# A change to a kernel

A Trainium2 kernel in raw Bass. Each change is traced through the code before it is run; then its result is given, and at the end why.

## The inputs

The reference program's inputs, by name, type and shape:

~~~text
L0_attn_x: float32 [4, 256, 256]
L0_attn_q_kernel: float32 [16, 256, 128]
L0_attn_kv_kernel: float32 [2, 8, 256, 128]
L0_attn_out_kernel: float32 [16, 128, 256]
L0_attn_q_norm_scale: float32 [128]
L0_attn_k_norm_scale: float32 [128]
L0_ffn_w_gate: float32 [256, 1024]
L0_ffn_w_up: float32 [256, 1024]
L0_ffn_w_down: float32 [1024, 256]
L1_attn_W_K: float32 [16, 128, 256]
L1_attn_W_Q: float32 [16, 128, 256]
L1_attn_W_V: float32 [16, 128, 256]
L1_attn_W_O: float32 [256, 2048]
L1_ffn_W1: float32 [1024, 256]
L1_ffn_W2: float32 [256, 1024]
L1_ffn_W3: float32 [1024, 256]
~~~

## The kernel

This version passes the check below. Parts that the changes do not touch are left out, as marked.

~~~python
from contextlib import ExitStack
import concourse.bass as bass
from concourse import mybir
F32 = mybir.dt.float32
F32R = mybir.dt.float32r
U8, U16 = mybir.dt.uint8, mybir.dt.uint16
ALU = mybir.AluOpType
ACT = mybir.ActivationFunctionType
AX_X = mybir.AxisListType.X
P = 128
D = 256
NC = D // P
TOK = 1024
TILES = TOK // P
DH = 128
PAIRS = 8
UNITS = 8 * PAIRS
HID = 1024
LN_EPS = 1e-5
RMS_EPS = 1e-6
ATTN_SCALE = 0.08838834764831845
ROPE_BASE = 10000.0
HIGH = 3.0e38
MASKED = -1.0e30
WA = (1024, 1536)
WA_FFN = 2048
WB = 512
WB_FFN = 1024
FIRST_SLOT, LOOP_FROM, LOOP_STEP, LOOPS, LAST_SLOT = -5, 11, 16, 3, 70
FIRST_TAIL = UNITS - 8 + 7
TAIL_SLOT = UNITS - 4
SECOND_OUTPUT_FROM, SECOND_OUTPUT_TQ = UNITS - 10, UNITS - 6
HI_HI, HI_LO, LO_HI = (0, 0), (0, 1), (1, 0)
PASSES = (HI_HI, HI_LO, LO_HI)
def live(it, c):
    return it is not None or 0 <= c < UNITS
def need(eng, sem, it, c, per=1):
    if it is not None:
        eng.wait_ge(sem, it * (LOOP_STEP * per) + max(c, 1))
    elif c > 0:
        eng.wait_ge(sem, c)
def need_pairs(eng, sem, it, c, per_pair):
    if it is not None:
        eng.wait_ge(sem, it * (2 * per_pair) + c)
    elif c > 0:
        eng.wait_ge(sem, c)
def build(nc, x_in, wa, wax, wb, wdown0, w2t, consts, scales, out):
    with ExitStack() as ctx:
        def sb(name, shape, dt=F32):
            return ctx.enter_context(nc.sbuf_tensor(name, shape, dt))
        def sem(name):
            return ctx.enter_context(nc.semaphore(name))
        bank = [ctx.enter_context(nc.psum_tensor(f"bank{i}", [P, 512], F32)) for i in range(8)]
        S_BANK, PJ_BANK, TQ_BANK, PT_BANK, O_BANK, OP_BANK = 0, 2, 4, 5, 6, 7
        x = sb("x", [P, TILES, D])
        xT = [sb("xT_hi", [P, NC, TOK], F32R), sb("xT_lo", [P, NC, TOK], F32R)]
        xn = sb("xn", [P, 4, D])
        raw_a = sb("raw_a", [P, 2, 1536])
        raw_b = sb("raw_b", [P, 2, WB_FFN])
        a_w = [[sb(f"a_{part}{s}", [P, WA_FFN], F32R) for part in ("hi", "lo")] for s in range(2)]
        b_w = [[sb(f"b_{part}{s}", [P, WB_FFN], F32R) for part in ("hi", "lo")] for s in range(2)]
        qk = sb("qk", [P, 4, TOK])
        v = sb("v", [P, 2, TILES, 2 * DH])
        enc = [sb("enc_hi", [P, 2, TOK], F32R), sb("enc_lo", [P, 2, TOK], F32R)]
# ... lines 65 to 90 left out
        gate = sb("gate", [P, 2, 512])
# ... lines 92 to 108 left out
        ln = {n: sem("ln_" + n) for n in ("stats", "mv", "ve", "r", "xn", "turned", "hi", "lo")}
# ... lines 110 to 112 left out
        at = [{n: sem(f"L{L}_{n}") for n in names} for L in range(2)]
        raw_as = [[sem(f"L{L}_raw_a{s}") for s in range(2)] for L in range(2)]
        raw_bs = [[sem(f"L{L}_raw_b{s}") for s in range(2)] for L in range(2)]
        fnames = ("whi", "w", "gate", "up", "silu", "h", "abs", "cmp", "hs", "hi", "lo", "whi2", "w2", "down", "xadd")
        ff = [{n: sem(f"F{f}_{n}") for n in fnames} for f in range(2)]
# ... lines 118 to 128 left out
        POOL_PIECES = 4
        def pieces_until(f, last):
            return max(i + 1 for i, p in enumerate(pieces[f]) if p[0] == last)
# ... lines 132 to 137 left out
        def ln_dve_bn(dve, st, t):
            nc.vector.bn_stats(ln_stats[:, t % 4, :], x[:, t, :]).then_inc(ln["stats"], 1)
        def ln_dve_aggr(dve, st, t):
            dve.wait_ge(ln["stats"], 8 * st + t + 1)
            nc.vector.bn_aggr(ln_mv[:, t, :], ln_stats[:, t % 4, :]).then_inc(ln["mv"], 1)
        def ln_dve_ve(dve, st, t):
            dve.wait_ge(ln["mv"], 8 * st + t + 1)
            nc.vector.tensor_scalar(ln_ve[:, t:t + 1], ln_mv[:, t, 1:2], LN_EPS, None, ALU.add).then_inc(ln["ve"], 1)
# ... lines 146 to 149 left out
        def ln_pool(pool, st, t):
            i = 8 * st + t
            pool.wait_ge(ln["ve"], i + 1)
            nc.gpsimd.tensor_tensor(ln_r[:, t:t + 1], ln_ve[:, t:t + 1], neg_half[:, 0:1], ALU.pow).then_inc(ln["r"], 1)
        def ln_dve_scale(dve, st, t):
            i = 8 * st + t
            dve.wait_ge(ln["r"], i + 1)
            if i >= 4:
                dve.wait_ge(ln["turned"], i - 3)
            nc.vector.tensor_scalar(xn[:, t % 4, :], x[:, t, :], ln_mv[:, t, 0:1], ln_r[:, t:t + 1],
                                    ALU.subtract, ALU.mult).then_inc(ln["xn"], 1)
        def ln_pe(pe, st, t, bk):
            i = 8 * st + t
            pe.wait_ge(ln["xn"], i + 1)
            for c in range(NC):
                mm = pe.transpose(bank[bk][:, c * P:(c + 1) * P], xn[:, t % 4, c * P:(c + 1) * P], ident)
            mm.then_inc(ln["turned"], 1)
        def ln_act(act, st, t, bk):
            i = 8 * st + t
            act.wait_ge(ln["turned"], i + 1)
            src = bank[bk][:, 0:D].rearrange("p (c t) -> p c t", c=NC)
            nc.scalar.copy(xT[0][:, :, t * P:(t + 1) * P], src).then_inc(ln["hi"], 1)
        def ln_dve_lo(dve, st, t, bk):
            i = 8 * st + t
            dve.wait_ge(ln["hi"], i + 1)
            src = bank[bk][:, 0:D].rearrange("p (c t) -> p c t", c=NC)
            nc.vector.tensor_tensor(xT[1][:, :, t * P:(t + 1) * P], src, xT[0][:, :, t * P:(t + 1) * P].bitcast(F32),
                                    ALU.subtract).then_inc(ln["lo"], 1)
        def output_bank(m):
            if m < SECOND_OUTPUT_FROM or m % 2:
                return bank[OP_BANK]
            return bank[TQ_BANK if m >= SECOND_OUTPUT_TQ else PJ_BANK]
        def pe_scores(pe, L, it, c):
            s = at[L]
            if live(it, c):
                u = c % 8
                b, hh = u // 2, u % 2
                need(pe, s["max"], it, 2 * c - 2, 2)
                if L == 0:
                    need(pe, s["tqev"], it, c - hh + 2)
                    q, k = hh, 2
                else:
                    need(pe, s["qkev"], it, c - u + 4 * (b // 2) + 2 * hh + 2)
                    q, k = 2 * hh, 2 * hh + 1
                ps = bank[S_BANK + c % 2]
                t0 = b * D
                pe.matmul(ps[:, 0:128], qk[:, q, t0:t0 + 128], qk[:, k, t0:t0 + 128], start=True, stop=True)
                pe.matmul(ps[:, 128:384], qk[:, q, t0 + 128:t0 + 256], qk[:, k, t0:t0 + 256],
                          start=True, stop=True).then_inc(s["scores"], 1)
        def pe_slot(pe, L, it, c):
            s = at[L]
            pe_scores(pe, L, it, c if c < TAIL_SLOT else c + 1)
            m = c + 5
            if live(it, m):
                t, slot = m % 8, (m // 8) % 2
                if t == 0:
                    if it is None and m == 0:
                        pe.wait_ge(s["a0"], 1 if L == 0 else 4)
                    else:
                        need_pairs(pe, s["a"], it, 4 * (m // 8), 4)
                if it is None and m < 8:
                    ready = m + 1 if L == 0 else 4 * (m // 4 + 1)
                    pe.wait_ge(ln["lo"], 16 * L + ready)
                ps = bank[PJ_BANK + m % 2]
                if L == 0:
# ... lines 215 to 218 left out
                else:
                    half, w = t // 4, t % 4
                    need(pe, s["qkev"], it, m - 1)
                    for i, (g, (l, r)) in enumerate([(g, p) for g in range(NC) for p in PASSES]):
                        mm = pe.matmul(ps[:, :], a_w[slot][l][:, g * 768 + w * P:g * 768 + (w + 1) * P],
                                       xT[r][:, g, half * 512:(half + 1) * 512], start=i == 0, stop=i == 5)
                mm.then_inc(s["proj"], 1)
            m = c - 6
            if live(it, m):
                t, slot = m % 8, (m // 8) % 2
                need(pe, s["elo"], it, m - t % 2 + 2)
                if t == 0:
                    need_pairs(pe, s["b"], it, 4 * (m // 8 + 1), 4)
                if m == SECOND_OUTPUT_FROM:
                    pe.wait_ge(s["rot" if L == 0 else "qkev"], UNITS - 1)
                elif m == SECOND_OUTPUT_TQ:
                    pe.wait_ge(s["tqev" if L == 0 else "vev"], UNITS)
                elif m > SECOND_OUTPUT_FROM:
                    pe.wait_ge(s["opadd"], m - 1)
                else:
                    need(pe, s["opadd"], it, m)
                for i, (h, (l, r)) in enumerate([(h, p) for h in range(2) for p in PASSES]):
                    mm = pe.matmul(output_bank(m)[:, 0:D], enc[l][:, h, t * P:(t + 1) * P],
                                   b_w[slot][r][:, h * D:(h + 1) * D], start=i == 0, stop=i == 5)
                mm.then_inc(s["op"], 1)
            if L == 1:
                m = c + 5
                if live(it, m):
                    t, slot = m % 8, (m // 8) % 2
                    if it is None and m < 8:
                        pe.wait_ge(ln["lo"], 16 + 4 * (m // 4 + 1))
                    need(pe, s["vev"], it, m)
                    for i, (g, (l, r)) in enumerate([(g, p) for g in range(NC) for p in PASSES]):
                        mm = pe.matmul(bank[TQ_BANK][:, 0:D], xT[l][:, g, t * P:(t + 1) * P],
                                       a_w[slot][r][:, g * 768 + 512:(g + 1) * 768], start=i == 0, stop=i == 5)
                    mm.then_inc(s["vproj"], 1)
            m = c - 2
            if live(it, m):
# ... lines 257 to 343 left out
        def dve_residual(dve, L, it, c):
            s, m = at[L], c - 7
            if live(it, m):
                need(dve, s["op"], it, m + 1)
                nc.vector.tensor_tensor(x[:, m % 8, :], output_bank(m)[:, 0:D], x[:, m % 8, :], ALU.add).then_inc(s["opadd"], 1)
        def dve_enc_lo(dve, L, it, c):
            s, m = at[L], c - 4
            if live(it, m):
                w = m % 8
                need(dve, s["ehi"], it, m + 1)
                dst = slice((w // 2) * D, (w // 2 + 1) * D)
                nc.vector.tensor_tensor(enc[1][:, w % 2, dst], bank[O_BANK][:, 0:D], enc[0][:, w % 2, dst].bitcast(F32),
                                        ALU.subtract).then_inc(s["elo"], 1)
# ... lines 357 to 407 left out
        def split(hi, lo, src, eng, s_hi, wait, s_lo):
            nc.gpsimd.tensor_tensor(hi, src, zero[:, 0:1].broadcast_to(list(src.shape)), ALU.add).then_inc(s_hi, 1)
            wait()
            nc.gpsimd.tensor_tensor(lo, src, hi.bitcast(F32), ALU.subtract).then_inc(s_lo, 1)
        def pool_slot(pool, L, it, c):
            s = at[L]
            if L == 0:
                m = c + 3
                if live(it, m):
# ... lines 417 to 421 left out
                    nc.gpsimd.tensor_tensor(rot_a[:, m % 2, :], rot_a[:, m % 2, :], rot_b[:, m % 2, :],
                                            ALU.add).then_inc(s["radd"], 1)
                    need(pool, s["radd"], it, m + 1)
                    need(pool, s["rp"], it, m + 1)
                    nc.gpsimd.tensor_tensor(rot_a[:, m % 2, 256:384], rot_a[:, m % 2, 256:384],
                                            rms_r[:, t, 2:3].broadcast_to([P, DH]), ALU.mult).then_inc(s["roped"], 1)
            m = c + 5
            if (it is not None or (8 if L == 0 else 0) <= m < 64) and m % 2 == 0:
                pair, part = m // 8 + 1, m % 8 // 2
                w, slot = WA[L] // 4, pair % 2
                if part == 0:
                    need_pairs(pool, raw_as[L][slot], it, 16 * (pair // 2 + 1), 8)
                    need(pool, s["proj"], it, 8 * (pair - 1))
                    if L == 1:
                        need(pool, s["vproj"], it, 8 * (pair - 1))
                    if L == 1 and it is None and pair == 1:
                        pool.wait_ge(ff[0]["up"], 16)
                cs = slice(part * w, (part + 1) * w)
                done = 4 * (pair - 1) + part + 1
                split(a_w[slot][0][:, cs], a_w[slot][1][:, cs], raw_a[:, slot, cs], pool, s["ahi"],
                      lambda: need_pairs(pool, s["ahi"], it, done, 4), s["a"])
            m = c - 6
            if (it is not None or -8 <= m < 56) and m % 2 == 0:
                pair, part = m // 8 + 1, m % 8 // 2
                w, slot = WB // 4, pair % 2
                if part == 0:
                    need_pairs(pool, raw_bs[L][slot], it, 16 * (pair // 2 + 1), 8)
                    need(pool, s["op"], it, 8 * (pair - 1))
                cs = slice(part * w, (part + 1) * w)
                done = 4 * pair + part + 1
                split(b_w[slot][0][:, cs], b_w[slot][1][:, cs], raw_b[:, slot, cs], pool, s["bhi"],
                      lambda: need_pairs(pool, s["bhi"], it, done, 4), s["b"])
        def slots(eng, L, body, head, tail):
            for c in range(FIRST_SLOT, LOOP_FROM):
                body(eng, L, None, c)
                head(c)
            with eng.Fori(0, LOOPS) as it:
                for j in range(LOOP_STEP):
                    body(eng, L, it, LOOP_FROM + j)
            for c in range(LOOP_FROM + LOOP_STEP * LOOPS, LAST_SLOT + 1):
                body(eng, L, None, c)
                tail(c - FIRST_TAIL)
        def pe_gate_up(pe, f, k, tiles=range(4)):
            s, L = ff[f], at[f]
            th, t = k // 2, k % 2
            base = 16 * f + 8
            for j in tiles:
                i = 4 * k + j
                r = i % 3
                if j == 0:
                    pe.wait_ge(ln["lo"], base + 4 * (th + 1))
                    if k < 2:
                        if k == 0:
                            pe.wait_ge(L["a"], 32)
                        if t == 1:
                            need_pieces(pe, f, "a9")
                        need_pieces(pe, f, "x0" if t == 0 else "x1")
                if i >= 3:
                    pe.wait_ge(s["silu"], i - 2)
                    pe.wait_ge(s["h"], i - 2)
                elif i == 0:
                    pe.wait_ge(L["max"], 2 * UNITS)
                    if f == 1:
                        pe.wait_ge(s_hadev, 4)
                elif i == 1:
                    pe.wait_ge(L["rot" if f == 0 else "qkev"], UNITS)
                else:
                    pe.wait_ge(L["ptev"], UNITS)
                    pe.wait_ge(ln["lo"], base + 4)
                for up in range(2):
                    ps = bank[2 * r + up]
                    for q, (g, (l, rr)) in enumerate([(g, p) for g in range(NC) for p in PASSES]):
                        c0 = g * HID + up * 512 + j * P
                        mm = pe.matmul(ps[:, :], a_w[t][l][:, c0:c0 + P], xT[rr][:, g, th * 512:(th + 1) * 512],
                                       start=q == 0, stop=q == 5)
                    mm.then_inc(s["up" if up else "gate"], 1)
                if k == 0:
                    for tile in ((4,), (5, 6), (7,), ())[j]:
                        if tile == 4:
                            pe.wait_ge(L["elo"], UNITS)
                        elif tile == 5:
                            pe.wait_ge(L["opadd"], UNITS)
                        else:
                            pe.wait_ge(ln["lo"], base + tile - 1)
                        ln_pe(pe, 2 * f + 1, tile, 6 + tile % 2)
        def hidden(f, k, j):
            return hid_late[k - 2][:, j, :] if f == 0 and k >= 2 else hid[:, k % 2, j, :]
        def pe_down(pe, f, k, tiles=range(4)):
            s, L = ff[f], at[f]
            t = k % 2
            for tt in tiles:
                d = 4 * k + tt
                if tt == 0:
                    if f == 0:
                        pe.wait_ge(s["hs"], 4 * k + 4)
                        if k < 2:
                            pe.wait_ge(raw_bs[0][t], 16 * 5)
                    else:
                        pe.wait_ge(s["hi"], 4 * k + 4)
                        pe.wait_ge(s["lo"], 4 * k + 4)
                        if k < 2:
                            need_pieces(pe, f, f"b{t}")
                if d < 2:
                    pe.wait_ge(ln["lo"], 16 * f + 16)
                if d >= 2:
                    pe.wait_ge(s["xadd"], d - 1)
                if f == 0:
                    for j in range(4):
                        mm = pe.matmul(bank[6 + d % 2][:, 0:D], hidden(0, k, j)[:, tt * P:(tt + 1) * P],
                                       raw_b[:, t, j * D:(j + 1) * D], start=j == 0, stop=j == 3)
                else:
                    for q, (j, (l, r)) in enumerate([(j, p) for j in range(4) for p in PASSES]):
                        mm = pe.matmul(bank[6 + d % 2][:, 0:D], encf[l][:, j, tt * P:(tt + 1) * P],
                                       b_w[t][r][:, j * D:(j + 1) * D], start=q == 0, stop=q == 11)
                mm.then_inc(s["down"], 1)
        def down_bank(f, d):
            return (bank[6], bank[7], *((bank[0], bank[1]) if f == 0 else (bank[2], bank[3])))[d % (2 if d < 12 else 4)]
        def pe_last_down(pe, f):
            s = ff[f]
            pe.wait_ge(s["xadd"], 12)
            pe.wait_ge(s["h"], 16 if f == 0 else 14)
            for tiles in ((0, 1), (2, 3)) if f == 0 else (range(4),):
                for j in range(4):
                    if f == 0:
                        pe.wait_ge(s["hs"], 12 + j + 1)
                    else:
                        pe.wait_ge(s["hi"], 12 + j + 1)
                        pe.wait_ge(s["lo"], 12 + j + 1)
                    for tt in tiles:
                        ps = down_bank(f, 12 + tt)[:, 0:D]
                        if f == 0:
                            mm = pe.matmul(ps, hidden(0, 3, j)[:, tt * P:(tt + 1) * P], raw_b[:, 1, j * D:(j + 1) * D],
                                           start=j == 0, stop=j == 3)
                        else:
                            for q, (l, r) in enumerate(PASSES):
                                mm = pe.matmul(ps, encf[l][:, j, tt * P:(tt + 1) * P], b_w[1][r][:, j * D:(j + 1) * D],
                                               start=j == 0 and q == 0, stop=j == 3 and q == 2)
                        if j == 3:
                            mm.then_inc(s["down"], 1)
        def pe_hadamard(pe, q):
            pe.wait_ge(at[1]["max"], 2 * UNITS)
            pe.wait_ge(s_bf, 6)
            if q >= 2:
                pe.wait_ge(s_hadev, q - 1)
            pe.matmul(bank[S_BANK + q % 2][:, :], had, w2_b[:, 2 * q:2 * q + 2, :].rearrange("p a d -> p (a d)"),
                      start=True, stop=True).then_inc(s_hadmm, 1)
        LN2_BANK = (2, 3, 4, 5, 6, 7, 0, 1)
        def pe_ffn0(pe):
            pe_gate_up(pe, 0, 0)
            pe_gate_up(pe, 0, 1)
            pe_gate_up(pe, 0, 2, (0, 1, 2))
            pe_down(pe, 0, 0)
            pe_gate_up(pe, 0, 2, (3,))
            pe_gate_up(pe, 0, 3, (0, 1))
            pe_down(pe, 0, 1)
            pe_gate_up(pe, 0, 3, (2, 3))
            for t in range(4):
                pe.wait_ge(ff[0]["h"], 14 + t // 2)
                ln_pe(pe, 2, t, LN2_BANK[t])
            pe_down(pe, 0, 2)
        def pe_ffn1(pe):
            pe_gate_up(pe, 1, 0)
            for k in range(1, 4):
                pe_gate_up(pe, 1, k, (0, 1))
                pe_down(pe, 1, k - 1)
                pe_gate_up(pe, 1, k, (2, 3))
            pe_last_down(pe, 1)
        def act_silu(act, f, i):
            s = ff[f]
            act.wait_ge(s["gate"], i + 1)
            if i >= 2:
                act.wait_ge(s["h"], i - 1)
            nc.scalar.activation(gate[:, i % 2, :], bank[2 * (i % 3)][:, :], ACT.Silu).then_inc(s["silu"], 1)
        def act_ln_gate(act, f):
            st = 2 * f + 1
            ln_act(act, st, 4, 6)
            act_silu(act, f, 0)
            ln_act(act, st, 5, 7)
            ln_act(act, st, 6, 6)
            if f == 0:
                act_piece(act, 4)
                act_piece(act, 5)
            act_silu(act, f, 1)
            ln_act(act, st, 7, 7)
            act_silu(act, f, 2)
            act_silu(act, f, 3)
        def act_hi(act, k, tiles=range(4)):
            if k == 0:
                act.wait_ge(at[1]["op"], UNITS)
            else:
                act.wait_ge(ff[1]["down"], 4 * k)
            for j in tiles:
                act.wait_ge(ff[1]["h"], 4 * k + j + 1)
                nc.scalar.copy(encf[0][:, j, :], hid[:, k % 2, j, :]).then_inc(ff[1]["hi"], 1)
        def act_hadamard(act, q):
            act.wait_ge(s_hadmm, q + 1)
            nc.scalar.mul(w2_a[:, 2 * q:2 * q + 2, :].rearrange("p a d -> p (a d)"), bank[S_BANK + q % 2][:, :],
                          float(HID) ** -0.5).then_inc(s_hadev, 1)
# ... lines 620 to 658 left out
        def dve_hidden(dve, f, i):
            s = ff[f]
            k, j = i // 4, i % 4
            dve.wait_ge(s["silu"], i + 1)
            dve.wait_ge(s["up"], i + 1)
            if i == 0:
                dve.wait_ge(at[f]["scores"], UNITS)
            if i == 8 and f == 0:
                dve.wait_ge(at[0]["pv"], UNITS)
            if k >= 2 and f == 1:
                dve.wait_ge(s["hi"], 4 * k - 8 + j + 1)
                dve.wait_ge(s["lo"], 4 * k - 8 + j + 1)
            nc.vector.tensor_tensor(hidden(f, k, j), bank[2 * (i % 3) + 1][:, :], gate[:, i % 2, :],
                                    ALU.mult).then_inc(s["h"], 1)
        def dve_ln_hidden(dve, f):
            st = 2 * f + 1
            ln_dve_scale(dve, st, 7)
            ln_dve_lo(dve, st, 4, 6)
            dve_hidden(dve, f, 0)
            ln_dve_lo(dve, st, 5, 7)
            ln_dve_lo(dve, st, 6, 6)
            if f == 0:
                dve_piece(dve, 4)
                dve_piece(dve, 5)
            dve_hidden(dve, f, 1)
            ln_dve_lo(dve, st, 7, 7)
            dve_hidden(dve, f, 2)
            dve_hidden(dve, f, 3)
        def dve_xadd(dve, f, k, tt):
            s = ff[f]
            d, t = 4 * k + tt, 4 * (k // 2) + tt
            dve.wait_ge(s["down"], d + 1)
            nc.vector.tensor_tensor(x[:, t, :], down_bank(f, d)[:, 0:D], x[:, t, :], ALU.add).then_inc(s["xadd"], 1)
            if f == 0 and k == 1:
                dve.wait_ge(s["xadd"], d + 1)
                ln_dve_stats(dve, 2, t)
# ... lines 695 to 719 left out
        def act_piece(act, n):
            hi, _, source = piece_views(act, 0, n)
            nc.scalar.copy(hi, source).then_inc(ff[0]["whi2"], 1)
        def dve_piece(dve, n):
            hi, lo, source = piece_views(dve, 0, n)
            dve.wait_ge(ff[0]["whi2"], n - POOL_PIECES + 1)
            nc.vector.tensor_tensor(lo, source, hi.bitcast(F32), ALU.subtract).then_inc(ff[0]["w2"], 1)
# ... lines 727 to 774 left out
        def dve_ffn1_lo(dve, k, tiles=range(4)):
# ... lines 776 to 797 left out
        def piece_views(eng, f, n):
            what, ring, slot, col, src, load = pieces[f][n]
            L = at[f]
            if ring == "a":
                eng.wait_ge(raw_as[f][slot], 16 * (load // 2 + 1))
                if what == "a9":
                    eng.wait_ge(L["proj"], UNITS)
                    if f == 1:
                        eng.wait_ge(L["vproj"], UNITS)
                source, dst = raw_a[:, slot, src:src + 512], a_w[slot]
            else:
                eng.wait_ge(L["op"], UNITS - 8 * (1 - slot))
                eng.wait_ge(s_hadev, 4)
                a = 4 * slot + src // D
                source = w2_a[:, a:a + 2, :].rearrange("p a d -> p (a d)")
                dst = b_w[slot]
            return dst[0][:, col:col + 512], dst[1][:, col:col + 512], source
        def pool_piece(pool, f, n):
            hi, lo, source = piece_views(pool, f, n)
            split(hi, lo, source, pool, ff[f]["whi"], lambda: pool.wait_ge(ff[f]["whi"], n + 1), ff[f]["w"])
        def pool_tail(pool, f):
            def tail(t):
                n = t + FIRST_TAIL - (LOOP_FROM + LOOP_STEP * LOOPS) - 1
                if 0 <= n < 4:
                    pool_piece(pool, f, n)
                if t >= 0:
                    ln_pool(pool, 2 * f + 1, t)
            return tail
        def pool_head(c):
            if c == -3:
                for t in range(4, 8):
                    ln_pool(nc.gpsimd, 2, t)
            if c == 1:
                nc.gpsimd.wait_ge(s_w2, 16)
                nc.gpsimd.wait_ge(ff[0]["hs"], 16)
            if 1 <= c <= 6:
                n = c - 1
                src, dst = ((w2_a, w2_b), (w2_b, w2_a))[n // 2 % 2]
                h = 4 >> n // 2
                a = src[:, :, :].rearrange("p (g s h) d -> p g s (h d)", s=2, h=h)
                b = dst[:, :, :].rearrange("p (g s h) d -> p g s (h d)", s=2, h=h)
                if n >= 2:
                    nc.gpsimd.wait_ge(s_bf, 2 * (n // 2))
                nc.gpsimd.tensor_tensor(b[:, :, n % 2, :], a[:, :, 0, :], a[:, :, 1, :],
                                        (ALU.add, ALU.subtract)[n % 2]).then_inc(s_bf, 1)
# ... lines 843 to 869 left out
                def load(it, pair):
                    load_a(it, pair)
                    load_b(it, pair)
# ... lines 873 to 926 left out
        QA = WA[0] // 4
        @block.scalar
        def _(act):
# ... lines 930 to 942 left out
            for L in range(2):
                def head(c):
                    if L == 0 and -4 <= c < 0:
                        ln_act(act, 0, c + 8, 6 + c % 2)
                    elif L == 1 and c == -2:
                        for t in range(4, 8):
                            ln_act(act, 2, t, LN2_BANK[t])
                def tail(t):
                    if 2 <= t < 6:
                        if t == 2:
                            act.wait_ge(at[L]["proj"], UNITS)
                            if L == 1:
                                act.wait_ge(at[L]["vproj"], UNITS)
                        ln_act(act, 2 * L + 1, t - 2, PJ_BANK + t % 2)
                    if L == 1 and 1 <= t < 5:
                        act_hadamard(act, t - 1)
                slots(act, L, act_slot, head, tail)
                (act_ffn0, act_ffn1)[L](act)
        @block.vector
        def _(dve):
# ... lines 963 to 984 left out
            dve.wait_ge(s_tab, 6)
            dve.wait_ge(s_mask, 16)
            for L in range(2):
                def tail(t):
                    st = 2 * L + 1
                    if 0 <= t:
                        dve.wait_ge(at[L]["opadd"], UNITS - 8 + t + 1)
                        ln_dve_bn(dve, st, t)
                    if 1 <= t:
                        ln_dve_scale(dve, st, t - 1)
                    if 0 <= t:
                        ln_dve_aggr(dve, st, t)
                    if 2 <= t < 6:
                        ln_dve_lo(dve, st, t - 2, PJ_BANK + t % 2)
                    if 0 <= t:
                        ln_dve_ve(dve, st, t)
                def head(c):
                    if L == 0 and -4 <= c < 0:
                        if c < -2:
                            ln_dve_scale(dve, 0, c + 10)
                        ln_dve_lo(dve, 0, c + 8, 6 + c % 2)
                    if L == 0 and -3 <= c < 1:
                        cs = slice((c + 3) * QA, (c + 4) * QA)
                        dve.wait_ge(at[0]["ahi"], c + 4)
                        nc.vector.tensor_tensor(a_w[1][1][:, cs], raw_a[:, 1, cs], a_w[1][0][:, cs].bitcast(F32),
                                                ALU.subtract).then_inc(at[0]["a"], 1)
                    if L == 1 and c == -4:
                        dve_count(dve, 3, 1)
                        dve_keep(dve, 3, 0)
                    elif L == 1 and c == -3:
                        dve_keep(dve, 3, 1)
                    elif L == 1 and c == -2:
                        for tt in (0, 2):
                            dve_xadd(dve, 0, 3, tt)
                            dve_xadd(dve, 0, 3, tt + 1)
                            dve.wait_ge(ff[0]["xadd"], 12 + tt + 2)
                            ln_dve_stats(dve, 2, 4 + tt, 5 + tt)
                        for t in range(4, 8):
                            ln_dve_scale(dve, 2, t)
                        for t in range(4, 8):
                            ln_dve_lo(dve, 2, t, LN2_BANK[t])
# ... lines 1026 to 1028 left out
        def _(pe):
# ... lines 1030 to 1032 left out
            for L in range(2):
                def head(c):
                    if L == 0 and -4 <= c < 0:
                        pe.wait_ge(ln["lo"], max(4, c + 7))
                        ln_pe(pe, 0, c + 8, 6 + c % 2)
                    elif L == 1 and c == -3:
                        pe_last_down(pe, 0)
                    elif L == 1 and c == -2:
                        for t in range(4, 8):
                            pe.wait_ge(ff[0]["xadd"], 12 + t - 3)
                            ln_pe(pe, 2, t, LN2_BANK[t])
                def tail(t):
                    if L == 1 and 1 <= t < 5:
                        pe_hadamard(pe, t - 1)
                    if 1 <= t < 5:
                        if t == 1:
                            pe.wait_ge(at[L]["rot" if L == 0 else "qkev"], UNITS)
                            pe.wait_ge(at[L]["opadd"], SECOND_OUTPUT_TQ - 1)
                        elif t >= 3:
                            pe.wait_ge(ln["lo"], 8 * (2 * L + 1) + t - 2)
                        ln_pe(pe, 2 * L + 1, t - 1, PJ_BANK + (t - 1) % 2)
                slots(pe, L, pe_slot, head, tail)
                (pe_ffn0, pe_ffn1)[L](pe)
def shape_constants(np):
    i = np.arange(P)
    ident = np.eye(P, dtype=np.float32)
    had = np.ones((1, 1), np.float32)
    while had.shape[0] < P:
        had = np.block([[had, had], [had, -had]])
    past, window = i[None, :] <= i[:, None], i[None, :] > i[:, None]
    low = np.float32(MASKED)
    tri = np.where(past, np.float32(0), low)
    win = np.where(window, np.float32(0), low)
    mask0 = -np.concatenate([tri, win, tri], 1)
    mask1 = np.concatenate([tri, np.zeros((P, P)), tri], 1)
    frac = np.arange(0, DH, 2, dtype=np.float32) / np.float32(DH)
    timescale = (np.float32(ROPE_BASE) ** frac).astype(np.float32)
    angle = np.arange(2 * P, dtype=np.float32)[:, None] / timescale
    cos, sin = np.cos(angle.astype(np.float64)), np.sin(angle.astype(np.float64))
    cos = np.concatenate([cos, cos], 1).reshape(2, P, DH).transpose(1, 0, 2).reshape(P, 2 * DH)
    sin = np.concatenate([-sin, sin], 1).reshape(2, P, DH).transpose(1, 0, 2).reshape(P, 2 * DH)
    return np.concatenate([ident, had, cos, sin, mask0, mask1], 1).astype(np.float32)
def kernel(**inputs):
# ... lines 1076 to 1079 left out
    def rows(w):
        return w.reshape(NC, P, -1).transpose(1, 0, 2)
# ... lines 1082 to 1086 left out
    def by_four(w):
        return w.reshape(D, 2, P, 4).transpose(0, 1, 3, 2).reshape(D, 2, 4 * P)
# ... lines 1089 to 1106 left out
    d = {n: nc.dram_tensor(f"in_{n}", v.shape, F32, kind="ExternalInput").ap() for n, v in arrays.items()}
    out = nc.dram_tensor("out", (TOK, D), F32, kind="ExternalOutput").ap()
# ... lines 1109 to 1113 left out
~~~

## The check

Each version is built for the chip and then run in the instruction-level simulator with its race detector on. The run must end, and the outputs must be finite and agree with the reference within bounds. A version can fail by a data race, a semaphore race, a deadlock, NaN or inf, wrong values, a read of memory that it has not written, or a refusal by the build. The simulator fills memory that was never written with NaN and refuses most reads of bytes that still belong to an earlier tile.

## Change 1, to the kernel above

~~~diff
--- before.py
+++ after.py
@@ -26,8 +26,8 @@
 WA_FFN = 2048
 WB = 512
 WB_FFN = 1024
-FIRST_SLOT, LOOP_FROM, LOOP_STEP, LOOPS, LAST_SLOT = -5, 11, 16, 3, 70
-FIRST_TAIL = UNITS - 8 + 7
+FIRST_SLOT, LOOP_FROM, LOOP_STEP, LOOPS, LAST_SLOT = -5, 11, 16, 2, 70
+BY_HALVES = UNITS - 16
 TAIL_SLOT = UNITS - 4
 SECOND_OUTPUT_FROM, SECOND_OUTPUT_TQ = UNITS - 10, UNITS - 6
 HI_HI, HI_LO, LO_HI = (0, 0), (0, 1), (1, 0)
@@ -39,6 +39,16 @@
         eng.wait_ge(sem, it * (LOOP_STEP * per) + max(c, 1))
     elif c > 0:
         eng.wait_ge(sem, c)
+def place(m):
+    if m < BY_HALVES:
+        return m // 8, m % 8
+    group = (m - BY_HALVES) // 4
+    return PAIRS - 2 + group % 2, 4 * (group // 2) + m % 4
+def last_tile(c):
+    m = c - 7
+    if m >= BY_HALVES and place(m)[0] == PAIRS - 1:
+        return place(m)[1]
+    return None
 def need_pairs(eng, sem, it, c, per_pair):
     if it is not None:
         eng.wait_ge(sem, it * (2 * per_pair) + c)
@@ -201,12 +211,13 @@
             pe_scores(pe, L, it, c if c < TAIL_SLOT else c + 1)
             m = c + 5
             if live(it, m):
-                t, slot = m % 8, (m // 8) % 2
+                pair, t = place(m)
+                slot = pair % 2
                 if t == 0:
                     if it is None and m == 0:
                         pe.wait_ge(s["a0"], 1 if L == 0 else 4)
                     else:
-                        need_pairs(pe, s["a"], it, 4 * (m // 8), 4)
+                        need_pairs(pe, s["a"], it, 4 * pair, 4)
                 if it is None and m < 8:
                     ready = m + 1 if L == 0 else 4 * (m // 4 + 1)
                     pe.wait_ge(ln["lo"], 16 * L + ready)
@@ -225,10 +236,11 @@
                 mm.then_inc(s["proj"], 1)
             m = c - 6
             if live(it, m):
-                t, slot = m % 8, (m // 8) % 2
-                need(pe, s["elo"], it, m - t % 2 + 2)
+                pair, t = place(m)
+                slot, e = pair % 2, m % 8
+                need(pe, s["elo"], it, m - m % 2 + 2)
                 if t == 0:
-                    need_pairs(pe, s["b"], it, 4 * (m // 8 + 1), 4)
+                    need_pairs(pe, s["b"], it, 4 * (pair + 1), 4)
                 if m == SECOND_OUTPUT_FROM:
                     pe.wait_ge(s["rot" if L == 0 else "qkev"], UNITS - 1)
                 elif m == SECOND_OUTPUT_TQ:
@@ -238,13 +250,13 @@
                 else:
                     need(pe, s["opadd"], it, m)
                 for i, (h, (l, r)) in enumerate([(h, p) for h in range(2) for p in PASSES]):
-                    mm = pe.matmul(output_bank(m)[:, 0:D], enc[l][:, h, t * P:(t + 1) * P],
+                    mm = pe.matmul(output_bank(m)[:, 0:D], enc[l][:, h, e * P:(e + 1) * P],
                                    b_w[slot][r][:, h * D:(h + 1) * D], start=i == 0, stop=i == 5)
                 mm.then_inc(s["op"], 1)
             if L == 1:
                 m = c + 5
                 if live(it, m):
-                    t, slot = m % 8, (m // 8) % 2
+                    t, slot = place(m)[1], place(m)[0] % 2
                     if it is None and m < 8:
                         pe.wait_ge(ln["lo"], 16 + 4 * (m // 4 + 1))
                     need(pe, s["vev"], it, m)
@@ -345,7 +357,8 @@
             s, m = at[L], c - 7
             if live(it, m):
                 need(dve, s["op"], it, m + 1)
-                nc.vector.tensor_tensor(x[:, m % 8, :], output_bank(m)[:, 0:D], x[:, m % 8, :], ALU.add).then_inc(s["opadd"], 1)
+                nc.vector.tensor_tensor(x[:, place(m)[1], :], output_bank(m)[:, 0:D], x[:, place(m)[1], :],
+                                        ALU.add).then_inc(s["opadd"], 1)
         def dve_enc_lo(dve, L, it, c):
             s, m = at[L], c - 4
             if live(it, m):
@@ -425,32 +438,45 @@
                     need(pool, s["rp"], it, m + 1)
                     nc.gpsimd.tensor_tensor(rot_a[:, m % 2, 256:384], rot_a[:, m % 2, 256:384],
                                             rms_r[:, t, 2:3].broadcast_to([P, DH]), ALU.mult).then_inc(s["roped"], 1)
+            if it is None and c >= BY_HALVES - 5:
+                for pair, part in LATE_A.get(c, ()):
+                    pool_a_part(pool, L, it, pair, part)
+                for pair, part in LATE_B.get(c, ()):
+                    pool_b_part(pool, L, it, pair, part)
+                return
             m = c + 5
-            if (it is not None or (8 if L == 0 else 0) <= m < 64) and m % 2 == 0:
-                pair, part = m // 8 + 1, m % 8 // 2
-                w, slot = WA[L] // 4, pair % 2
-                if part == 0:
-                    need_pairs(pool, raw_as[L][slot], it, 16 * (pair // 2 + 1), 8)
-                    need(pool, s["proj"], it, 8 * (pair - 1))
-                    if L == 1:
-                        need(pool, s["vproj"], it, 8 * (pair - 1))
-                    if L == 1 and it is None and pair == 1:
-                        pool.wait_ge(ff[0]["up"], 16)
-                cs = slice(part * w, (part + 1) * w)
-                done = 4 * (pair - 1) + part + 1
-                split(a_w[slot][0][:, cs], a_w[slot][1][:, cs], raw_a[:, slot, cs], pool, s["ahi"],
-                      lambda: need_pairs(pool, s["ahi"], it, done, 4), s["a"])
+            if (it is not None or (8 if L == 0 else 0) <= m) and m % 2 == 0:
+                pool_a_part(pool, L, it, m // 8 + 1, m % 8 // 2)
             m = c - 6
-            if (it is not None or -8 <= m < 56) and m % 2 == 0:
-                pair, part = m // 8 + 1, m % 8 // 2
-                w, slot = WB // 4, pair % 2
-                if part == 0:
-                    need_pairs(pool, raw_bs[L][slot], it, 16 * (pair // 2 + 1), 8)
-                    need(pool, s["op"], it, 8 * (pair - 1))
-                cs = slice(part * w, (part + 1) * w)
-                done = 4 * pair + part + 1
-                split(b_w[slot][0][:, cs], b_w[slot][1][:, cs], raw_b[:, slot, cs], pool, s["bhi"],
-                      lambda: need_pairs(pool, s["bhi"], it, done, 4), s["b"])
+            if (it is not None or -8 <= m) and m % 2 == 0:
+                pool_b_part(pool, L, it, m // 8 + 1, m % 8 // 2)
+        LATE_A = {43: ((7, 0),), 44: ((7, 1),), 45: ((7, 2),), 46: ((7, 3),),
+                  56: ((8, 0),), 57: ((8, 1),), 58: ((8, 2),), 59: ((8, 3),)}
+        LATE_B = {44: ((5, 3),), 47: ((6, 0),), 49: ((6, 1),), 51: ((6, 2),), 53: ((6, 3),),
+                  54: ((7, 0), (7, 1)), 55: ((7, 2), (7, 3))}
+        def pool_a_part(pool, L, it, pair, part):
+            s, w, slot = at[L], WA[L] // 4, pair % 2
+            if part == 0:
+                need_pairs(pool, raw_as[L][slot], it, 16 * (pair // 2 + 1), 8)
+                last = 8 * (pair - 1) if pair < PAIRS else UNITS - 4
+                need(pool, s["proj"], it, last)
+                if L == 1:
+                    need(pool, s["vproj"], it, last)
+                if L == 1 and it is None and pair == 1:
+                    pool.wait_ge(ff[0]["up"], 16)
+            cs = slice(part * w, (part + 1) * w)
+            done = 4 * (pair - 1) + part + 1
+            split(a_w[slot][0][:, cs], a_w[slot][1][:, cs], raw_a[:, slot, cs], pool, s["ahi"],
+                  lambda: need_pairs(pool, s["ahi"], it, done, 4), s["a"])
+        def pool_b_part(pool, L, it, pair, part):
+            s, w, slot = at[L], WB // 4, pair % 2
+            if part == 0:
+                need_pairs(pool, raw_bs[L][slot], it, 16 * (pair // 2 + 1), 8)
+                need(pool, s["op"], it, 8 * (pair - 1))
+            cs = slice(part * w, (part + 1) * w)
+            done = 4 * pair + part + 1
+            split(b_w[slot][0][:, cs], b_w[slot][1][:, cs], raw_b[:, slot, cs], pool, s["bhi"],
+                  lambda: need_pairs(pool, s["bhi"], it, done, 4), s["b"])
         def slots(eng, L, body, head, tail):
             for c in range(FIRST_SLOT, LOOP_FROM):
                 body(eng, L, None, c)
@@ -460,16 +486,17 @@
                     body(eng, L, it, LOOP_FROM + j)
             for c in range(LOOP_FROM + LOOP_STEP * LOOPS, LAST_SLOT + 1):
                 body(eng, L, None, c)
-                tail(c - FIRST_TAIL)
-        def pe_gate_up(pe, f, k, tiles=range(4)):
+                tail(c)
+        GATE_BANKS = ((2, 3), (0, 1), (5, 4))
+        def gate_bank(i, up):
+            return bank[GATE_BANKS[i % 3][up]]
+        def pe_gate_or_up(pe, f, i, up):
             s, L = ff[f], at[f]
+            k, j = i // 4, i % 4
             th, t = k // 2, k % 2
-            base = 16 * f + 8
-            for j in tiles:
-                i = 4 * k + j
-                r = i % 3
+            if up == 0:
                 if j == 0:
-                    pe.wait_ge(ln["lo"], base + 4 * (th + 1))
+                    pe.wait_ge(ln["lo"], 16 * f + 8 + 4 * (th + 1))
                     if k < 2:
                         if k == 0:
                             pe.wait_ge(L["a"], 32)
@@ -479,31 +506,36 @@
                 if i >= 3:
                     pe.wait_ge(s["silu"], i - 2)
                     pe.wait_ge(s["h"], i - 2)
-                elif i == 0:
+                elif i == 1:
                     pe.wait_ge(L["max"], 2 * UNITS)
                     if f == 1:
                         pe.wait_ge(s_hadev, 4)
-                elif i == 1:
-                    pe.wait_ge(L["rot" if f == 0 else "qkev"], UNITS)
-                else:
+                elif i == 2:
                     pe.wait_ge(L["ptev"], UNITS)
-                    pe.wait_ge(ln["lo"], base + 4)
-                for up in range(2):
-                    ps = bank[2 * r + up]
-                    for q, (g, (l, rr)) in enumerate([(g, p) for g in range(NC) for p in PASSES]):
-                        c0 = g * HID + up * 512 + j * P
-                        mm = pe.matmul(ps[:, :], a_w[t][l][:, c0:c0 + P], xT[rr][:, g, th * 512:(th + 1) * 512],
-                                       start=q == 0, stop=q == 5)
-                    mm.then_inc(s["up" if up else "gate"], 1)
-                if k == 0:
-                    for tile in ((4,), (5, 6), (7,), ())[j]:
-                        if tile == 4:
-                            pe.wait_ge(L["elo"], UNITS)
-                        elif tile == 5:
-                            pe.wait_ge(L["opadd"], UNITS)
-                        else:
-                            pe.wait_ge(ln["lo"], base + tile - 1)
-                        ln_pe(pe, 2 * f + 1, tile, 6 + tile % 2)
+            elif i == 2:
+                pe.wait_ge(L["opadd"], UNITS)
+            for q, (g, (l, rr)) in enumerate([(g, p) for g in range(NC) for p in PASSES]):
+                c0 = g * HID + up * 512 + j * P
+                mm = pe.matmul(gate_bank(i, up)[:, :], a_w[t][l][:, c0:c0 + P], xT[rr][:, g, th * 512:(th + 1) * 512],
+                               start=q == 0, stop=q == 5)
+            mm.then_inc(s["up" if up else "gate"], 1)
+        def pe_gate_up(pe, f, k, tiles=range(4)):
+            for j in tiles:
+                pe_gate_or_up(pe, f, 4 * k + j, 0)
+                pe_gate_or_up(pe, f, 4 * k + j, 1)
+        def pe_ln_gate(pe, f):
+            L, st, base = at[f], 2 * f + 1, 16 * f + 8
+            pe.wait_ge(L["elo"], UNITS)
+            ln_pe(pe, st, 4, 6)
+            pe.wait_ge(L["opadd"], UNITS)
+            ln_pe(pe, st, 5, 7)
+            pe_gate_or_up(pe, f, 2, 1)
+            pe.wait_ge(ln["lo"], base + 5)
+            ln_pe(pe, st, 6, 6)
+            pe_gate_or_up(pe, f, 3, 0)
+            pe.wait_ge(ln["lo"], base + 6)
+            ln_pe(pe, st, 7, 7)
+            pe_gate_or_up(pe, f, 3, 1)
         def hidden(f, k, j):
             return hid_late[k - 2][:, j, :] if f == 0 and k >= 2 else hid[:, k % 2, j, :]
         def pe_down(pe, f, k, tiles=range(4)):
@@ -535,11 +567,11 @@
                                        b_w[t][r][:, j * D:(j + 1) * D], start=q == 0, stop=q == 11)
                 mm.then_inc(s["down"], 1)
         def down_bank(f, d):
-            return (bank[6], bank[7], *((bank[0], bank[1]) if f == 0 else (bank[2], bank[3])))[d % (2 if d < 12 else 4)]
+            return (bank[6], bank[7], bank[0], bank[1])[d % (2 if d < 12 else 4)]
         def pe_last_down(pe, f):
             s = ff[f]
             pe.wait_ge(s["xadd"], 12)
-            pe.wait_ge(s["h"], 16 if f == 0 else 14)
+            pe.wait_ge(s["h"], 14)
             for tiles in ((0, 1), (2, 3)) if f == 0 else (range(4),):
                 for j in range(4):
                     if f == 0:
@@ -565,9 +597,9 @@
                 pe.wait_ge(s_hadev, q - 1)
             pe.matmul(bank[S_BANK + q % 2][:, :], had, w2_b[:, 2 * q:2 * q + 2, :].rearrange("p a d -> p (a d)"),
                       start=True, stop=True).then_inc(s_hadmm, 1)
-        LN2_BANK = (2, 3, 4, 5, 6, 7, 0, 1)
+        LN2_BANK = (0, 1, 4, 5, 6, 7, 0, 1)
         def pe_ffn0(pe):
-            pe_gate_up(pe, 0, 0)
+            pe_ln_gate(pe, 0)
             pe_gate_up(pe, 0, 1)
             pe_gate_up(pe, 0, 2, (0, 1, 2))
             pe_down(pe, 0, 0)
@@ -580,7 +612,7 @@
                 ln_pe(pe, 2, t, LN2_BANK[t])
             pe_down(pe, 0, 2)
         def pe_ffn1(pe):
-            pe_gate_up(pe, 1, 0)
+            pe_ln_gate(pe, 1)
             for k in range(1, 4):
                 pe_gate_up(pe, 1, k, (0, 1))
                 pe_down(pe, 1, k - 1)
@@ -591,19 +623,17 @@
             act.wait_ge(s["gate"], i + 1)
             if i >= 2:
                 act.wait_ge(s["h"], i - 1)
-            nc.scalar.activation(gate[:, i % 2, :], bank[2 * (i % 3)][:, :], ACT.Silu).then_inc(s["silu"], 1)
+            nc.scalar.activation(gate[:, i % 2, :], gate_bank(i, 0)[:, :], ACT.Silu).then_inc(s["silu"], 1)
         def act_ln_gate(act, f):
             st = 2 * f + 1
             ln_act(act, st, 4, 6)
-            act_silu(act, f, 0)
             ln_act(act, st, 5, 7)
             ln_act(act, st, 6, 6)
             if f == 0:
                 act_piece(act, 4)
+            ln_act(act, st, 7, 7)
+            if f == 0:
                 act_piece(act, 5)
-            act_silu(act, f, 1)
-            ln_act(act, st, 7, 7)
-            act_silu(act, f, 2)
             act_silu(act, f, 3)
         def act_hi(act, k, tiles=range(4)):
             if k == 0:
@@ -668,21 +698,20 @@
             if k >= 2 and f == 1:
                 dve.wait_ge(s["hi"], 4 * k - 8 + j + 1)
                 dve.wait_ge(s["lo"], 4 * k - 8 + j + 1)
-            nc.vector.tensor_tensor(hidden(f, k, j), bank[2 * (i % 3) + 1][:, :], gate[:, i % 2, :],
+            nc.vector.tensor_tensor(hidden(f, k, j), gate_bank(i, 1)[:, :], gate[:, i % 2, :],
                                     ALU.mult).then_inc(s["h"], 1)
         def dve_ln_hidden(dve, f):
             st = 2 * f + 1
             ln_dve_scale(dve, st, 7)
             ln_dve_lo(dve, st, 4, 6)
-            dve_hidden(dve, f, 0)
             ln_dve_lo(dve, st, 5, 7)
+            dve_hidden(dve, f, 2)
             ln_dve_lo(dve, st, 6, 6)
             if f == 0:
                 dve_piece(dve, 4)
+            ln_dve_lo(dve, st, 7, 7)
+            if f == 0:
                 dve_piece(dve, 5)
-            dve_hidden(dve, f, 1)
-            ln_dve_lo(dve, st, 7, 7)
-            dve_hidden(dve, f, 2)
             dve_hidden(dve, f, 3)
         def dve_xadd(dve, f, k, tt):
             s = ff[f]
@@ -806,7 +835,7 @@
                         eng.wait_ge(L["vproj"], UNITS)
                 source, dst = raw_a[:, slot, src:src + 512], a_w[slot]
             else:
-                eng.wait_ge(L["op"], UNITS - 8 * (1 - slot))
+                eng.wait_ge(L["op"], UNITS - 4 * (1 - slot))
                 eng.wait_ge(s_hadev, 4)
                 a = 4 * slot + src // D
                 source = w2_a[:, a:a + 2, :].rearrange("p a d -> p (a d)")
@@ -816,12 +845,12 @@
             hi, lo, source = piece_views(pool, f, n)
             split(hi, lo, source, pool, ff[f]["whi"], lambda: pool.wait_ge(ff[f]["whi"], n + 1), ff[f]["w"])
         def pool_tail(pool, f):
-            def tail(t):
-                n = t + FIRST_TAIL - (LOOP_FROM + LOOP_STEP * LOOPS) - 1
-                if 0 <= n < 4:
-                    pool_piece(pool, f, n)
-                if t >= 0:
+            def tail(c):
+                t = last_tile(c)
+                if t is not None:
                     ln_pool(pool, 2 * f + 1, t)
+                if 60 <= c < 64:
+                    pool_piece(pool, f, c - 60)
             return tail
         def pool_head(c):
             if c == -3:
@@ -947,15 +976,19 @@
                     elif L == 1 and c == -2:
                         for t in range(4, 8):
                             ln_act(act, 2, t, LN2_BANK[t])
-                def tail(t):
-                    if 2 <= t < 6:
-                        if t == 2:
+                def tail(c):
+                    t = last_tile(c - 2)
+                    if t is not None and t < 4:
+                        if t == 0:
                             act.wait_ge(at[L]["proj"], UNITS)
                             if L == 1:
                                 act.wait_ge(at[L]["vproj"], UNITS)
-                        ln_act(act, 2 * L + 1, t - 2, PJ_BANK + t % 2)
-                    if L == 1 and 1 <= t < 5:
-                        act_hadamard(act, t - 1)
+                        ln_act(act, 2 * L + 1, t, PJ_BANK + t % 2)
+                    if L == 1 and c in (65, 66):
+                        act_hadamard(act, 2 * (c - 65))
+                        act_hadamard(act, 2 * (c - 65) + 1)
+                    if c in (66, 68, 70):
+                        act_silu(act, L, (c - 66) // 2)
                 slots(act, L, act_slot, head, tail)
                 (act_ffn0, act_ffn1)[L](act)
         @block.vector
@@ -985,19 +1018,21 @@
             dve.wait_ge(s_tab, 6)
             dve.wait_ge(s_mask, 16)
             for L in range(2):
-                def tail(t):
-                    st = 2 * L + 1
-                    if 0 <= t:
-                        dve.wait_ge(at[L]["opadd"], UNITS - 8 + t + 1)
+                def tail(c):
+                    st, t, last, early = 2 * L + 1, last_tile(c), last_tile(c - 1), last_tile(c - 2)
+                    if t is not None:
+                        dve.wait_ge(at[L]["opadd"], c - 6)
                         ln_dve_bn(dve, st, t)
-                    if 1 <= t:
-                        ln_dve_scale(dve, st, t - 1)
-                    if 0 <= t:
+                    if last is not None:
+                        ln_dve_scale(dve, st, last)
+                    if t is not None:
                         ln_dve_aggr(dve, st, t)
-                    if 2 <= t < 6:
-                        ln_dve_lo(dve, st, t - 2, PJ_BANK + t % 2)
-                    if 0 <= t:
+                    if early is not None and early < 4:
+                        ln_dve_lo(dve, st, early, PJ_BANK + early % 2)
+                    if t is not None:
                         ln_dve_ve(dve, st, t)
+                    if c in (67, 69):
+                        dve_hidden(dve, L, (c - 67) // 2)
                 def head(c):
                     if L == 0 and -4 <= c < 0:
                         if c < -2:
@@ -1041,16 +1076,21 @@
                         for t in range(4, 8):
                             pe.wait_ge(ff[0]["xadd"], 12 + t - 3)
                             ln_pe(pe, 2, t, LN2_BANK[t])
-                def tail(t):
-                    if L == 1 and 1 <= t < 5:
-                        pe_hadamard(pe, t - 1)
-                    if 1 <= t < 5:
-                        if t == 1:
+                def tail(c):
+                    if L == 1 and c in (64, 65):
+                        pe_hadamard(pe, 2 * (c - 64))
+                        pe_hadamard(pe, 2 * (c - 64) + 1)
+                    t = last_tile(c - 1)
+                    if t is not None and t < 4:
+                        if t == 0:
                             pe.wait_ge(at[L]["rot" if L == 0 else "qkev"], UNITS)
+                        elif t >= 2:
+                            pe.wait_ge(ln["lo"], 8 * (2 * L + 1) + t - 1)
+                        if t == 2:
                             pe.wait_ge(at[L]["opadd"], SECOND_OUTPUT_TQ - 1)
-                        elif t >= 3:
-                            pe.wait_ge(ln["lo"], 8 * (2 * L + 1) + t - 2)
-                        ln_pe(pe, 2 * L + 1, t - 1, PJ_BANK + (t - 1) % 2)
+                        ln_pe(pe, 2 * L + 1, t, PJ_BANK + t % 2)
+                    if 65 <= c < 70:
+                        pe_gate_or_up(pe, L, (c - 65) // 2, (c - 65) % 2)
                 slots(pe, L, pe_slot, head, tail)
                 (pe_ffn0, pe_ffn1)[L](pe)
 def shape_constants(np):
~~~

### Trace

1. The diff in order.
- Constants: `LOOPS` goes 3 to 2, `BY_HALVES = 48`, and `place` and `last_tile` are new.
- `pe_slot`: projection, output and vproj take tile and weight slot from `place`. `enc` is read at `e = m % 8`, and the `a`/`b` waits use `pair`.
- `dve_residual`: the x tile comes from `place`.
- `pool_slot`: weight splits from c = 43 come from `LATE_A` and `LATE_B`. The pair 8 wait becomes proj (and vproj) 60.
- `slots` passes c to the tail. Gate/up moves to banks (2,3), (0,1), (5,4) and is split into halves, with `pe_ln_gate` new.
- `down_bank` uses 0,1 for both f, `pe_last_down` waits h 14, and `LN2_BANK` starts (0, 1, ...).
- ACT/DVE gate order, the `piece_views` op wait (60 for slot 0) and the pool tail change.
- ACT, DVE and PE tails: layer norm of the last pair's tiles starts earlier, and hadamard and the first gates move into slots 64 to 70.

2. Loop split. The head covers c = -5..10. The loop covers 2 × 16 slots, 11..42, and the tail 43..70. Inside the loop the Python value of c is 11..26, so m = c + 5 is at most 31 and `place` gives the old m // 8, m % 8. At c = 43, m = 48 is the first projection by halves. The split lands exactly on the boundary.

3. `place` by hand: m = 48..51 gives pair 6, t 0..3. m = 52..55 gives pair 7, t 0..3. m = 56..59 gives pair 6, t 4..7. m = 60..63 gives pair 7, t 4..7. Is `enc` addressed consistently? `dve_enc_lo` writes at w = m % 8 and `pe_slot` reads at `e = m % 8`. Parity of t and m agree, so the two heads of a batch stay together. The evacuations into `qk` and `v` sit in left-out lines of act_slot.

4. Weights a. Pair 7 is split at c = 43..46 after proj 48, which is PE c = 42 (m = 47). Each part brings `a` to 4·6 + part + 1, so 28 after part 3. PE m = 52 (c = 47) waits for a ≥ 28, and m = 48 waits for 24, which loop slot c = 41 (m = 46, pair 6 part 3) supplies. Pair 8 overwrites `a_w[0]`, last read by pair 6 at m = 59. `last = UNITS - 4` is 60 and is reached at PE c = 54, while Pool asks at c = 56. No cycle.

5. Weights b. The old part for c = 44 was m = 38, pair 5 part 3, as `LATE_B[44]` has it. Pair 6 waits for op 40 (m = 39, PE c = 45) at Pool c = 47..53, giving b = 28. PE m = 48 (c = 54) waits for 28. Pair 7 waits for op 48 (PE c = 53) at Pool c = 54, 55, giving 32, and PE m = 52 (c = 58) waits for 32. The counts match. The loads behind them are in load_a and load_b, left out.

6. Tail slots. `last_tile(c)` with m = c - 7 gives t 0..3 at c = 59..62 and t 4..7 at c = 67..70. DVE therefore does bn_stats of tile 0 at c = 59 with `dve.wait_ge(at[L]["opadd"], c - 6)` = 53, that is residual m = 52, and scales it at c = 60. PE uses `last_tile(c - 1)`, so `ln_pe` of tiles 0..3 runs at c = 60..63. Before the change it ran at c = 64..67.

7. Which banks do those transposes meet? `ln_pe(pe, 2 * L + 1, t, PJ_BANK + t % 2)` puts tile 0 in bank 2. The unchanged `output_bank` sends even m from `SECOND_OUTPUT_FROM` = 54 to bank 2 until `SECOND_OUTPUT_TQ` = 58, so m = 54 and m = 56 use bank 2. In `pe_slot` the output is m = c - 6, so m = 54 is issued in the body of c = 60. `slots` then runs `tail(60)`, the transposes of tile 0 into columns 0:256 of the same bank.

8. Does anything hold tile 0's transposes until the output of m = 54 has been read? The reader is `dve_residual`, m = c - 7, so DVE slot 61. That slot number agrees with the tail's own wait for opadd c - 6. PE's waits for t = 0 are `pe.wait_ge(at[L]["rot" if L == 0 else "qkev"], UNITS)` and `pe.wait_ge(ln["xn"], i + 1)`. The first concerns projection evacuations. The second, value 9, is met by `ln_dve_scale` in DVE's tail of slot 60, before the residual of m = 54 in slot 61. The removed code waited `at[L]["opadd"], SECOND_OUTPUT_TQ - 1` (57) before the first tile. Now that wait stands only under `if t == 2`.

9. Could rot 64 come late enough to hide this? Unit 62 at PE c = 61 needs tqev 64, and the rotations are likely finished independently of residual 54. Even a late arrival would order nothing against that read. The DVE residual waits only for op 55, which the finished matmul of m = 54 meets, so it can run before, during or after the transposes. The Trainium skill's PSUM page says the hardware neither arbitrates nor stalls when a TensorE write and a VectorE read meet in one bank and quadrant. Here they touch the same bytes too. TensorE's in-order matmuls do not help, since the reader is on another engine.

10. The reverse direction. At c = 62 PE issues output m = 56 into bank 2 after `pe.wait_ge(s["opadd"], m - 1)` = 55, met in DVE slot 61. Tile 0's `ln_dve_lo` reads bank 2 in DVE's tail of slot 61, later than that residual, and `ln_act` reads it in ACT's slot 61. PE's tail at c = 61 (t = 1) has no ln lo wait, so these reads are also unordered with the m = 56 matmul. That makes a second race on bank 2.

11. Remaining places. Tile 2 at c = 62 waits for lo of tile 0 and opadd 57, so the m = 56 result is safe from it. Tile 1 and tile 3 use bank 3, which no output uses. Hadamard q = 2 at PE c = 65 waits for hadev 1, supplied by ACT's tail of slot 65 from q = 0 issued at PE c = 64. Gate i = 0 in banks 2 and 3 waits for ln lo of base + 4, after tiles 2 and 3. Gate i = 1 in banks 0 and 1 waits for max 128. The up half of i = 2 in bank 4 waits for opadd 64, which clears outputs m = 58..62.

12. Weighing. The weight schedules and the reordered tiles close. Bank 2 does not: from slot 60 of L = 0, PE's transposes of tile 0 may overwrite output 54 before or while DVE reads it, and no semaphore orders the two on any schedule. It comes before any gate or up matmul. If the overwrite wins, residual values are wrong too, but a detector of unordered accesses should report it first. The forecast is a data race on PSUM bank 2.

Verdict before the run: it fails with a data race (chance of passing: 4 in 100).

### Result

The version failed with a data race.

~~~text
PsumBankConflict: PSUM bank conflict (core 0): DVE READ(bank2) and the earlier PE WRITE(bank2) both use PSUM bank 2, partitions 0-31, and nothing orders them: the earlier instruction is PE instruction #1341 and engine DVE is only synchronized with PE instructions through #1331.
Prior Instruction I-7625 :  PE Matmult out=[dt.float32@bank2_set+128:[[512, 128], [1, 128]]] in=[dt.float32@cst_set:[[1536, 128], [1, 128]], dt.float32@xn_set+128:[[1024, 128], [1, 128]]] start_tensor_calc=True stop_tensor_calc=True is_transpose=True tile_size=(128, 128) tile_position=(0, 0)  update:S[ln_turned]++1
Current Instruction I-4670 : DVE TensorTensor wait:S[L0_op]>=55 out=[dt.float32@x_set+512:[[2048, 128], [1, 256]]] in=[dt.float32@bank2_set:[[512, 128], [1, 256]], dt.float32@x_set+512:[[2048, 128], [1, 256]]] op=AluOpType.add  update:S[L0_opadd]++1
~~~

## Trying a fix

Steps 7 and 8 found it: I-7625 is tile 0's second transpose (`bank2_set+128`), I-4670 residual 54, waiting `L0_op` 55 and adding into tile 2 (`x_set+512`). Step 10's reverse race shares the cure: keep all four tiles in bank 3, each after its predecessor's lo.

~~~diff
--- before.py
+++ after.py
@@ -984,5 +984,5 @@
                             if L == 1:
                                 act.wait_ge(at[L]["vproj"], UNITS)
-                        ln_act(act, 2 * L + 1, t, PJ_BANK + t % 2)
+                        ln_act(act, 2 * L + 1, t, PJ_BANK + 1)
                     if L == 1 and c in (65, 66):
                         act_hadamard(act, 2 * (c - 65))
@@ -1029,5 +1029,5 @@
                         ln_dve_aggr(dve, st, t)
                     if early is not None and early < 4:
-                        ln_dve_lo(dve, st, early, PJ_BANK + early % 2)
+                        ln_dve_lo(dve, st, early, PJ_BANK + 1)
                     if t is not None:
                         ln_dve_ve(dve, st, t)
@@ -1085,9 +1085,7 @@
                         if t == 0:
                             pe.wait_ge(at[L]["rot" if L == 0 else "qkev"], UNITS)
-                        elif t >= 2:
-                            pe.wait_ge(ln["lo"], 8 * (2 * L + 1) + t - 1)
-                        if t == 2:
-                            pe.wait_ge(at[L]["opadd"], SECOND_OUTPUT_TQ - 1)
-                        ln_pe(pe, 2 * L + 1, t, PJ_BANK + t % 2)
+                        else:
+                            pe.wait_ge(ln["lo"], 8 * (2 * L + 1) + t)
+                        ln_pe(pe, 2 * L + 1, t, PJ_BANK + 1)
                     if 65 <= c < 70:
                         pe_gate_or_up(pe, L, (c - 65) // 2, (c - 65) % 2)
~~~

Bank 2 then holds only outputs 54 and 56 until gate 0, and output 59's wait for opadd 58 precedes that gate. In bank 3, rot or qkev 64 frees projection 63, and each lo follows its hi. Tile 1 now waits in PE's slot 61 for DVE's tail of slot 61, which needs ACT's tail; a cycle looks unlikely. Gate 15, moved to banks 2 and 3, may still meet layer 1's first projections, whose ordering rests on left-out lines. Chance of passing: 70 in 100.

The patched version passed the check.

The run reports no bank conflict and ends with values within bounds, though the patched version was not run on a chip. The patch cures the fault: tiles 0 to 3 no longer touch bank 2. It gives up alternating two banks, so each transpose after tile 0's waits for its predecessor's reads. The forecast's worry about gate 15 was a guess at left-out lines; this run reported nothing there.

## Why change 1 failed

The deciding rule is that two engines must not use one PSUM bank and quadrant unless something orders them; the simulator's detector enforces it. Before the change one wait, for the residual of output 56, stood ahead of the transposes of both tail tiles that use the bank; the change left it ahead of tile 2's only. The Trainium skill's PSUM page adds that a colliding reader mostly gets wrong data. The failing version was not run on a chip, where residual 54 could read wrong data.

The trace in hindsight. The forecast of the trace was right, and step 8 decided it. The recount found a loose phrase in step 1: the Hadamard work already ran in slots 64 to 67 before the change. Step 10's "second race" on output 56 was not reported by any run. It rests partly on left-out DVE lines, since PE's wait on `s["max"]` before the scores in slot 62 might order those reads. The patched version lacks it, because tile 0 no longer uses bank 2. Step 9's claim that rotations finish independently also leans on left-out lines. The passing run clears the weight schedules of steps 4 and 5 in the simulator, with the left-out loads included.

To carry over. When a change moves a PSUM write to an earlier slot, list the other users of that bank in the slots it now enters, and check that some chain of waits orders each use by another engine against the first write, and not only against a later one.
